# A change to a kernel

A Trainium2 kernel in raw Bass. Each change is traced through the code before it is run; then its result is given, and at the end why.

## The inputs

The reference program's inputs, by name, type and shape:

~~~text
x: float32 [2, 1024, 256]
ctx_1024: float32 [2, 154, 256]
mask_BxS2_bf1: bool [2, 154]
mask_Bx1xSxS2_bk1: bool [2, 1, 1024, 154]
g_xattn: float32 [4]
g_ffn: float32 [4]
L0_xattn_Wq: float32 [256, 256]
L0_xattn_Wk: float32 [256, 256]
L0_xattn_Wv: float32 [256, 256]
L0_xattn_Wo: float32 [256, 256]
L0_ffn_router_w: float32 [8, 256]
L0_ffn_w1: float32 [8, 256, 1024]
L0_ffn_w2: float32 [8, 1024, 256]
L1_xattn_Wq: float32 [256, 256]
L1_xattn_bq: float32 [256]
L1_xattn_Wkv: float32 [256, 512]
L1_xattn_bkv: float32 [512]
L1_xattn_Wo: float32 [256, 256]
L1_xattn_bo: float32 [256]
L1_ffn_g1: float32 [256]
L1_ffn_w_qkv: float32 [256, 768]
L1_ffn_w_o: float32 [256, 256]
L1_ffn_g2: float32 [256]
L1_ffn_w_router: float32 [256, 8]
L1_ffn_w1: float32 [8, 256, 512]
L1_ffn_w2: float32 [8, 512, 256]
L2_ffn_router_w: float32 [8, 256]
L2_ffn_w1: float32 [8, 256, 1024]
L2_ffn_w2: float32 [8, 1024, 256]
L3_xattn_Wq: float32 [256, 256]
L3_xattn_bq: float32 [256]
L3_xattn_Wk: float32 [256, 256]
L3_xattn_bk: float32 [256]
L3_xattn_Wv: float32 [256, 256]
L3_xattn_bv: float32 [256]
L3_xattn_Wo: float32 [256, 256]
L3_xattn_bo: float32 [256]
L3_ffn_W1: float32 [4, 256, 1024]
L3_ffn_b1: float32 [4, 1024]
L3_ffn_W2: float32 [4, 1024, 256]
L3_ffn_b2: float32 [4, 256]
L3_ffn_Wg: float32 [256, 4]
L3_ffn_bg: float32 [4]
~~~

## The kernel

This version passes the check below. Parts that the changes do not touch are left out, as marked.

~~~python
from contextlib import ExitStack
import numpy as np
import concourse.bass as bass
from concourse import mybir
ALU = mybir.AluOpType
ACT = mybir.ActivationFunctionType
F32 = mybir.dt.float32
BF16 = mybir.dt.bfloat16
I32 = mybir.dt.int32
U8 = mybir.dt.uint8
AX_X = mybir.AxisListType.X
P = 128
B = 2
S = 1024
# ... lines 15 to 20 left out
NT = T // P
TPB = S // P
# ... lines 23 to 36 left out
        self.n_exp, self.ks, self.n_tiles, self.stride = n_exp, ks, n_tiles, stride
# ... lines 38 to 44 left out
    def next(self):
        self.total += 1
        return self.total + self.earlier
    def turn(self, i, per):
        self.first, self.earlier, self.per = self.total, i * per, per
# ... lines 50 to 94 left out
def build(nc, a, out):
# ... lines 96 to 103 left out
    def at(sem, n):
        return begun[sem] + n
    def advance(*grown):
        for sem, n in grown:
            begun[sem] += n
    dve_step = semaphore("dve_step")
    chosen = semaphore("chosen")
    cleared = semaphore("cleared")
    counted = semaphore("counted")
# ... lines 113 to 117 left out
    exps_made = semaphore("exps_made")
# ... lines 119 to 121 left out
    kept_made = semaphore("kept_made")
    loaded = semaphore("loaded")
    logits = semaphore("logits")
# ... lines 125 to 127 left out
    pe_out = semaphore("pe_out")
# ... lines 129 to 155 left out
    tables_in = semaphore("tables_in")
    member = semaphore("member")
    membership_kept = semaphore("membership_kept")
    placed = semaphore("placed")
    place_out = semaphore("place_out")
# ... lines 161 to 188 left out
    def sbuf(name, shape, dt=F32):
        named[name] = named.get(name, 0) + 1
        return nc.sbuf_tensor(name + (str(named[name]) if named[name] > 1 else ""), shape, dt)
    with ctx:
        ps = ctx.enter_context(nc.psum_tensor("banks", [P, 8, 512], F32))
# ... lines 194 to 210 left out
        def prepare():
            with ExitStack() as own:
                def tmp(name, shape, dt=F32):
                    return own.enter_context(sbuf(name, shape, dt))
# ... lines 215 to 262 left out
            advance((loaded, 16 * 8), (x_loaded, 16), (pe_out, 3), (cst, 1), (cleared, 1), (filled, 16 * -(-SLOT_TILES // NT)))
        def normalise(src, dst, mean, eps, gcol=None, also=None):
            with nc.Block() as block:
                @block.vector
                def _(dve):
# ... lines 268 to 276 left out
                    if mean:
                        nc.vector.tensor_scalar(nrm[:, 0, :], mv[:, :, 1], eps, None, ALU.add).then_inc(dve_step, 1)
                        dve.wait_ge(dve_step, at(dve_step, step.next()))
                    else:
                        nc.vector.tensor_tensor(nrm[:, 1, :], mv[:, :, 0], mv[:, :, 0], ALU.mult).then_inc(dve_step, 1)
                        dve.wait_ge(dve_step, at(dve_step, step.next()))
                        nc.vector.scalar_tensor_tensor(nrm[:, 0, :], mv[:, :, 1], eps, nrm[:, 1, :], ALU.add, ALU.add).then_inc(dve_step, 1)
# ... lines 284 to 295 left out
                    advance((dve_step, step.total))
# ... lines 297 to 321 left out
            advance((var_ready, 1), (std_ready, 1), (row_ready, NT), (pe_out, NT // 2), (evac, NT // 2))
        def load_weights(pairs, meanwhile=None):
# ... lines 324 to 334 left out
            advance((loaded, 16 * len(pairs)))
        def transpose_weights(pairs):
# ... lines 337 to 348 left out
                def _(act):
                    for n, (dst, src) in enumerate(pairs):
                        for ki in range(KD):
                            act.wait_ge(pe_out, at(pe_out, 2 * n + ki + 1))
                            nc.scalar.copy(dst[:, ki, :], ps[:, (n % 4) * 2 + ki, 0:D]).then_inc(evac, 1)
# ... lines 354 to 360 stand in the diff
                    flat = CT[:, :, :, :].rearrange("p k b l -> p k (b l)")
                    for ch in range(ch_n):
                        if ch >= 2:
                            pe.wait_ge(evac, at(evac, ch - 1))
                        for bank, w, bias in ((ch % 2, wkA, bkA), (2 + ch % 2, wkB, bkB)):
# ... lines 366 to 388 left out
                def _(dve):
                    step = Steps()
                    for ch in range(ch_n):
                        dve.wait_ge(pe_out, at(pe_out, ch + 1))
                        src = ps[:, ch % 2, 0:B * L].rearrange("p (b l) -> p b l", b=B)
                        if cosk is not None:
# ... lines 395 to 400 left out
                            nc.vector.tensor_tensor(kr[:, 0], kr[:, 0], kr[:, 1], ALU.add).then_inc(dve_step, 1)
# ... lines 402 to 415 left out
                    advance((dve_step, step.total))
            advance((pe_out, ch_n), (evac, ch_n), (v_out, 2 * B))
        def attention0():
            with ExitStack() as own:
                def tmp(name, shape, dt=F32):
                    return own.enter_context(sbuf(name, shape, dt))
# ... lines 422 to 425 left out
                with ExitStack() as own2:
                    R = [own2.enter_context(sbuf(f"a0r{i}", [P, KD, D], F32)) for i in range(4)]
# ... lines 428 to 431 left out
                keys_values(KB, VM, VT, 8, hm8, float(D) ** -0.5, wk, wv)
# ... lines 433 to 449 left out
                advance((pe_out, 8))
# ... lines 451 to 459 left out
                for b in range(B):
                    with nc.Block() as block:
# ... lines 462 to 484 left out
                        def _(dve):
# ... lines 486 to 502 left out
                            advance((dve_step, step.total))
# ... lines 504 to 513 left out
                        def _(act):
                            for u, rows, m, hh in units:
                                act.wait_ge(max_ready, at(max_ready, u + 1))
                                nc.scalar.activation(EX[0:rows, u, :].rearrange("p (n q) -> p n q", n=2), ps[0:rows, 2 * (u % 2):2 * (u % 2) + 2, :],
                                                         ACT.Exp, bias=nm[0:rows, u:u + 1], accum_out=sm[0:rows, u:u + 1]).then_inc(probs, 1)
                    advance((scores_made, H + NG), (max_ready, H + NG), (probs, H + NG), (v_scaled, 1), (pv, 8), (sums_copied, 8),
                            *((s_, 256) for s_ in heads_stored))
                project_out(wo, None, tg[:, 0:1])
        def route(mode, n_exp, wr, gate, plan, bias=None, capacity=None):
            R = n_exp * NT
            ks, n_tiles = plan.ks, plan.n_tiles
            with ExitStack() as own:
                def tmp(name, shape, dt=F32):
                    return own.enter_context(sbuf("r_" + name, shape, dt))
                pr = tmp("pr", [P, n_exp, NT])
                w = tmp("w", [P, n_exp, NT])
                oh = [tmp(f"oh{i}", [P, n_exp, NT]) for i in range(2)]
                m = tmp("m", [P, 8, NT])
                ohT = [tmp(f"ohT{i}", [P, P]) for i in range(2)]
# ... lines 533 to 539 stand in the diff
                firstof, earlier, sameexp, before, through, first_tile, tile_rows, spare = plan.tables
                begun_tiles = tmp("begun_tiles", [P, SLOT_TILES])
                place = tmp("place", [P, 2, NT])
                def bc(v):
                    return v.unsqueeze(1).broadcast_to([P, n_exp, NT])
                def by_tile(v):
                    return v.rearrange("p e c -> p c e")
                with nc.Block() as block:
                    @block.tensor
                    def _(pe):
# ... lines 550 to 557 left out
                        if mode == "first":
                            pe.wait_ge(tables_in, at(tables_in, 128))
                            for i in range(2):
                                pe.wait_ge(chosen, at(chosen, i + 1))
                                nc.tensor.transpose(ps[:, 1 + i, 0:P], oh[i][:, :, :].rearrange("p e c -> p (e c)"), ident[:, :]).then_inc(pe_out, 1)
                            for i in range(2):
                                pe.wait_ge(counted, at(counted, i + 1))
                                nc.tensor.matmul(ps[:, 3 + i, 0:1], earlier[:, :], cs[i][:, P - 1:P], start=True, stop=True).then_inc(pe_out, 1)
                            for i in range(2):
                                pe.wait_ge(kept_made, at(kept_made, i + 1))
                                nc.tensor.transpose(ps[:, 5 + i, 0:P], keep[i][:, :], ident[:, :]).then_inc(pe_out, 1)
                        if mode == "best":
# ... lines 570 to 579 stand in the diff
                        if mode == "top2" or mode == "top1":
                            pe.wait_ge(tables_in, at(tables_in, 128))
                        pe.wait_ge(placed, at(placed, 1))
                        nc.tensor.transpose(ps[0:R, 7, 0:P], taken[:, :, :].rearrange("p e c -> p (e c)"), ident[:, :]).then_inc(place_out, 1)
                        pe.wait_ge(placed, at(placed, 2))
                        nc.tensor.matmul(ps[0:R, 7, P:P + 1], earlier[0:R, 0:R], cs[0][0:R, P - 1:P], start=True, stop=True)
                        nc.tensor.matmul(ps[0:R, 7, P + 1:P + 2], sameexp[0:R, 0:R], cs[0][0:R, P - 1:P], start=True, stop=True).then_inc(place_out, 1)
                        pe.wait_ge(placed, at(placed, 3))
                        nc.tensor.matmul(ps[0:R, 7, P + 2:P + 3], before[0:R, 0:R], col[0:R, 2:3], start=True, stop=True)
                        nc.tensor.matmul(ps[0:R, 7, P + 3:P + 4], through[0:R, 0:R], col[0:R, 2:3], start=True, stop=True).then_inc(place_out, 1)
                        pe.wait_ge(placed, at(placed, 4))
                        nc.tensor.transpose(ps[:, 7, 0:R], cs[1][0:R, :], ident[0:R, 0:R])
                        nc.tensor.matmul(ps[0:1, 7, 256:256 + n_tiles], first_tile[0:R, 0:1], begun_tiles[0:R, 0:n_tiles],
                                         start=True, stop=True).then_inc(place_out, 1)
                    @block.scalar
                    def _(act):
                        act.wait_ge(logits, at(logits, 1))
                        nc.scalar.activation(pr[:, :, :], pr[:, :, :], ACT.Exp).then_inc(exps_made, 1)
                    @block.vector
                    def _(dve):
# ... lines 600 to 605 left out
                        nc.vector.tensor_tensor(pr[:, :, :], pr[:, :, :], bc(m[:, 0, :]), ALU.subtract).then_inc(logits, 1)
                        dve.wait_ge(exps_made, at(exps_made, 1))
                        nc.vector.tensor_reduce(m[:, 0, :], by_tile(pr[:, :, :]), AX_X, ALU.add).then_inc(dve_step, 1)
# ... lines 609 to 613 left out
                        dve.wait_ge(tables_in, at(tables_in, 128))
                        for i in range(ks):
                            nc.vector.tensor_reduce(m[:, 2 + i, :], by_tile(pr[:, :, :]), AX_X, ALU.max).then_inc(dve_step, 1)
                            dve.wait_ge(dve_step, at(dve_step, step.next()))
                            nc.vector.tensor_tensor(w[:, :, :], pr[:, :, :], bc(m[:, 2 + i, :]), ALU.is_equal).then_inc(dve_step, 1)
# ... lines 619 to 623 left out
                            ins = nc.vector.tensor_tensor(oh[i][:, :, :], w[:, :, :], bc(m[:, 4, :]), ALU.is_equal)
                            ins.then_inc(dve_step, 1)
                            dve.wait_ge(dve_step, at(dve_step, step.next()))
                            if i == 0 and ks == 2:
                                nc.vector.scalar_tensor_tensor(pr[:, :, :], oh[0][:, :, :], -2.0, pr[:, :, :], ALU.mult, ALU.add).then_inc(dve_step, 1)
                                dve.wait_ge(dve_step, at(dve_step, step.next()))
                        if mode == "top1":
                            nc.vector.tensor_scalar(G[:, :, :], oh[0][:, :, :], gate, None, ALU.mult).then_inc(dve_step, 1)
                            dve.wait_ge(dve_step, at(dve_step, step.next()))
                        if mode in ("first", "top2"):
                            eps = 1e-9 if mode == "top2" else 0.0
                            nc.vector.scalar_tensor_tensor(m[:, 5, :], m[:, 2, :], eps, m[:, 3, :], ALU.add, ALU.add).then_inc(dve_step, 1)
# ... lines 636 to 642 left out
                        if mode == "first":
                            nc.vector.engine_nop().then_inc(chosen, 2)
                            for i in range(2):
# ... lines 646 to 648 left out
                                nc.vector.tensor_tensor_scan(cs[i][:, :], ones[:, 0:P], ohT[i][:, :], 0.0, ALU.mult, ALU.add).then_inc(counted, 1)
                            for i in range(2):
                                dve.wait_ge(counted, at(counted, i + 1))
                                dve.wait_ge(pe_out, at(pe_out, 4 + i))
                                nc.vector.tensor_scalar(cs[i][:, :], cs[i][:, :], ps[:, 3 + i, 0:1], float(capacity), ALU.add, ALU.is_le).then_inc(dve_step, 1)
                                dve.wait_ge(dve_step, at(dve_step, step.next()))
                                nc.vector.tensor_tensor(keep[i][:, :], cs[i][:, :], ohT[i][:, :], ALU.mult).then_inc(kept_made, 1)
# ... lines 656 to 658 left out
                        if mode in ("first", "top2", "best"):
                            dst = w if mode == "best" else G
# ... lines 661 to 663 left out
                            nc.vector.tensor_tensor(dst[:, :, :], part[:, :, :], taken[:, :, :], ALU.add).then_inc(dve_step, 1)
                            dve.wait_ge(dve_step, at(dve_step, step.next()))
                        if mode == "best":
                            nc.vector.engine_nop().then_inc(chosen, 1)
                            gT = ohT[0]
                            dve.wait_ge(pe_out, at(pe_out, 2))
# ... lines 670 to 695 stand in the diff
                            dve.wait_ge(dve_step, at(dve_step, step.next()))
# ... lines 697 to 703 stand in the diff
                        dve.wait_ge(place_out, at(place_out, 1))
                        nc.vector.tensor_copy(ohT[0][0:R, :], ps[0:R, 7, 0:P]).then_inc(dve_step, 1)
                        dve.wait_ge(dve_step, at(dve_step, step.next()))
                        nc.vector.tensor_tensor_scan(cs[0][0:R, :], ones[0:R, 0:P], ohT[0][0:R, :], 0.0, ALU.mult, ALU.add).then_inc(placed, 1)
                        dve.wait_ge(place_out, at(place_out, 2))
                        nc.vector.tensor_copy(col[0:R, 3:5], ps[0:R, 7, P:P + 2]).then_inc(dve_step, 1)
                        dve.wait_ge(dve_step, at(dve_step, step.next()))
                        nc.vector.tensor_scalar(ohT[1][0:R, 0:NT], tile_rows[0:R, 0:NT], col[0:R, 4:5], None, ALU.is_lt, ALU.add,
                                                accum_out=col[0:R, 2:3]).then_inc(placed, 1)
                        dve.wait_ge(place_out, at(place_out, 3))
                        nc.vector.tensor_copy(col[0:R, 5:7], ps[0:R, 7, P + 2:P + 4]).then_inc(dve_step, 1)
                        dve.wait_ge(dve_step, at(dve_step, step.next()))
                        nc.vector.tensor_scalar(cs[1][0:R, :], cs[0][0:R, :], col[0:R, 3:4], col[0:R, 5:6], ALU.add, ALU.add)
                        nc.vector.tensor_scalar(begun_tiles[0:R, 0:n_tiles], tile_rows[0:R, 0:n_tiles], col[0:R, 6:7], None, ALU.is_ge).then_inc(placed, 1)
                        dve.wait_ge(place_out, at(place_out, 4))
                        nc.vector.tensor_scalar(plan.offset[0:1, :], ps[0:1, 7, 256:256 + n_tiles], float(n_exp - 1), float(plan.stride), ALU.min, ALU.mult)
                        nc.vector.tensor_tensor(taken[:, :, :], taken[:, :, :], ps[:, 7, 0:R].rearrange("p (e c) -> p e c", e=n_exp), ALU.mult).then_inc(dve_step, 1)
                        dve.wait_ge(dve_step, at(dve_step, step.next()))
                        for i in range(ks):
                            nc.vector.tensor_tensor(part[:, :, :], taken[:, :, :], oh[i][:, :, :], ALU.mult)
                            nc.vector.tensor_tensor(w[:, :, :], G[:, :, :], oh[i][:, :, :], ALU.mult).then_inc(dve_step, 1)
                            dve.wait_ge(dve_step, at(dve_step, step.next()))
# ... lines 726 to 741 stand in the diff
                ("first_tile", [P, 1]), ("tile_rows", [P, SLOT_TILES]), ("spare", [P, 2, NT]))]
            w1 = tmp("w1", [P, n_exp, KD, ff])
            w2 = tmp("w2", [P, n_exp, ff // P, D])
            bs = None if b1d is None else tmp("bs", [1, n_exp, KD * ff])
            with nc.Block() as block:
                @block.sync
                def _(sp):
                    for table, source in zip(tables, (a["firstof"].rearrange("p (e c) -> p e c", e=E8), a["earlier"], a["sameexp"],
                                                      a["experts_before"], a["experts_through"], a["first_tile"], a["tile_rows"],
                                                      a["spare"].rearrange("p (i c) -> p i c", i=2))):
                        sp.dma_start(table[...], source).then_inc(tables_in, 16)
# ... lines 753 to 761 left out
        def experts(ff, weights, func, plan, rows, gcol=None):
            n_exp, ks, n_tiles, stride = plan.n_exp, plan.ks, plan.n_tiles, plan.stride
            fc = ff // P
            put, result = a["expert_rows"], a["expert_results"][0:n_tiles * P, :]
            with ExitStack() as own:
                def tmp(name, shape, dt=F32):
                    return own.enter_context(sbuf("e_" + name, shape, dt))
# ... lines 769 to 778 left out
                with nc.Block() as block:
                    @block.gpsimd
                    def _(pool):
                        for c in range(NT):
                            for i in range(ks):
                                nc.gpsimd.indirect_dma_start(put, bass.IndirectOffsetOnAxis(ap=plan.to[:, i, c:c + 1], axis=0),
                                                             rows[:, c, :], None).then_inc(rows_put, 16)
                        pool.wait_ge(rows_put, at(rows_put, 16 * ks * NT))
                n_loaded = 16 * (2 * n_exp + (2 if bs is not None else 0))
                advance((rows_put, 16 * ks * NT))
# ... lines 789 to 932 left out
                with nc.Block() as block:
# ... lines 934 to 940 left out
                    def _(dve):
                        step = Steps()
                        for g in range(NT // 4):
                            dve.wait_ge(rows_in[g], at(rows_in[g], 64 * ks))
# ... lines 945 to 953 left out
                def tmp(name, shape, dt=F32):
                    return own.enter_context(sbuf(name, shape, dt))
# ... lines 956 to 1004 left out
                def tmp(nm_, shape, dt=F32):
                    return own.enter_context(sbuf(name + nm_, shape, dt))
# ... lines 1007 to 1023 left out
        def attention1():
            with ExitStack() as own:
                def tmp(name, shape, dt=F32):
                    return own.enter_context(sbuf("a1" + name, shape, dt))
# ... lines 1028 to 1047 left out
                with nc.Block() as block:
                    @block.vector
                    def _(dve):
# ... lines 1051 to 1056 left out
                        nc.vector.tensor_scalar(mf[:, :], mf[:, :], -1.0, 3e38, ALU.add, ALU.mult).then_inc(cst, 1)
# ... lines 1058 to 1064 left out
                def tmp(name, shape, dt=F32):
                    return own.enter_context(sbuf("a3" + name, shape, dt))
# ... lines 1067 to 1079 left out
        def bf16_parts(items):
            with ExitStack() as own:
                def tmp(name, shape, dt=F32):
                    return own.enter_context(sbuf("p_" + name, shape, dt))
                F = tmp("F", [P, 2, 512])
                turned2 = tmp("turned", [P, 2, 512])
                R = tmp("R", [P, 3, 512])
                PB = tmp("PB", [P, 4, 3, 512], BF16)
                n_items = len(items)
                with nc.Block() as block:
# ... lines 1090 to 1106 left out
                    def _(dve):
                        step = Steps()
                        def project(i):
# ... lines 1110 to 1122 left out
                            nc.vector.tensor_tensor(F[:, i % 2, 0:n], turned2[:, 0, 0:n], turned2[:, 1, 0:n], ALU.add).then_inc(f_ready, 1)
# ... lines 1124 to 1139 left out
                        advance((dve_step, step.total))
# ... lines 1141 to 1154 left out
                    def _(sp):
                        for i, (_, n, ch, col, _, _, _, _, parts, _) in enumerate(items):
                            sp.wait_ge(parts_ready, at(parts_ready, i + 1))
                            sp.dma_start(parts.rearrange("(i r) t -> r i t", i=3)[ch * P:(ch + 1) * P, :, col:col + n],
# ... lines 1159 to 1161 left out
                advance((pe_out, n_items), (f_ready, n_items), (first_cast, n_items), (rest_ready, n_items), (second_cast, n_items),
                        (parts_ready, n_items), *((parts_stored[j], 16 * len(range(j, n_items, 4))) for j in range(4)))
        def attention_by_heads(name, nk, causal, values, mask=None, mask_row=None):
            kts = [(t * P, min(P, nk - t * P)) for t in range(-(-nk // P))]
            if causal is not None:
                by_query = [[(j, half * 512, min(512, (j + 1) * P - half * 512), 0)] for j in range(TPB) for half in range(1 + j // 4)]
                by_key = [(t, q0, min(S - q0, 512)) for t in range(TPB) for q0 in range(t * P, S, 512)]
                at_block = {t: sum(TPB - u for u in range(t)) for t in range(TPB)}
                n_blocks = at_block[TPB - 1] + 1
            else:
                per = 512 // nk
                by_query = [[(j, 0, nk, (j - j0) * nk) for j in range(j0, min(j0 + per, TPB))] for j0 in range(0, TPB, per)]
                by_key = [(t, q0, 512) for t in range(len(kts)) for q0 in range(0, S, 512)]
                at_block = {t: TPB * t for t in range(len(kts))}
                n_blocks = TPB * len(kts)
            n1, n2 = len(by_query), len(by_key)
            groups = [[(t, max(QW * g, t * P) if causal is not None else QW * g) for t in range(len(kts))
                       if causal is None or t * P < QW * (g + 1)] for g in range(4)]
            rounds = [[(g, t, q0, QW * (g + 1) - q0, n == len(groups[g]) - 1) for g in range(4) if n < len(groups[g])
                       for t, q0 in [groups[g][n]]] for n in range(max(map(len, groups)))]
# ... lines 1182 to 1185 left out
            with ExitStack() as own:
                def tmp(nm_, shape, dt=F32):
                    return own.enter_context(sbuf(name + nm_, shape, dt))
                QS = [tmp(f"QS{i}", [P, T], BF16) for i in range(2)]
                KS = [tmp(f"KS{i}", [P, B * nk], BF16) for i in range(2)]
                PT = [tmp(f"PT{i}", [P, n_blocks, P]) for i in range(2)]
# ... lines 1192 to 1228 left out
                advance((cleared, 2), (cst, 4), (loaded, 64 if mask_row is not None else 0))
                with nc.Block() as block:
# ... lines 1231 to 1248 left out
                    def _(pe):
                        def step(h, par, turn, b, find, make, add, store):
                            u = 2 * h + b
                            def maxima(i):
# ... lines 1253 to 1264 left out
                                for j, k0, n, col in by_query[i]:
                                    diagonal = causal is not None and k0 + n == (j + 1) * P
                                    ins = nc.tensor.matmul(bank[:, col:col + n], q[:, b * S + j * P:b * S + (j + 1) * P],
                                                           k[:, b * nk + k0:b * nk + k0 + n], start=(mask is None),
                                                           stop=not diagonal and (mask is None or j == by_query[i][-1][0]), skip_group_check=(mask is not None))
                                    if diagonal:
                                        ins = nc.tensor.matmul(bank[:, n - P:n], identb[:, :], causal, start=False, stop=True)
                                ins.then_inc(by_query_out, 1)
                            ub, upar = (b + 1) % 2, (par + 1) % 2 if b == 0 else par
                            def turn_maxima():
                                pe.wait_ge(split_ready, at(split_ready, u))
                                for j in range(TPB):
                                    ins = nc.tensor.matmul(ps[0:3, MAXIMA + j // 4, (j % 4) * P:(j % 4 + 1) * P], N3[:, ub, j, :], identb[:, :],
                                                           start=True, stop=True)
                                ins.then_inc(max_turned, 1)
                            def probabilities(i):
# ... lines 1281 to 1285 left out
                                t, q0, n = by_key[i]
                                k0, kn = kts[t]
                                bank = ps[0:kn, BY_KEY + (ub * n2 + i) % 2, :]
                                diagonal = causal is not None and q0 == t * P
                                ins = nc.tensor.matmul(bank[:, 0:n], k[:, ub * nk + k0:ub * nk + k0 + kn], q[:, ub * S + q0:ub * S + q0 + n],
                                                       start=True, stop=not diagonal and mask is None)
                                if diagonal:
                                    ins = nc.tensor.matmul(bank[:, 0:P], causal, identb[:, :], start=False, stop=True)
                                if mask is not None:
                                    for j in range(n // P):
                                        ins = nc.tensor.matmul(bank[:, j * P:(j + 1) * P], mask[:, ub * TPB + q0 // P + j, k0:k0 + kn], identb[:, :],
                                                               start=False, stop=(j == n // P - 1))
                                ins.then_inc(by_key_out, 1)
                            def sums(i):
                                if i == 0:
                                    pe.wait_ge(exp_made, at(exp_made, (u - 1) * n2))
                                    pe.wait_ge(values_in, at(values_in, u - 1))
                                    if not isinstance(u, int) or u > 3:
# ... lines 1304 to 1312 stand in the diff
                            ops = [("f", i, (i + .5) / n1) for i in range(n1) if find]
                            ops += [("m", i, .5 + .5 * (i + .5) / n2 if causal is None else .3 + .7 * (i + .5) / n2) for i in range(n2) if make]
                            ops += [("t", 0, .45 if causal is None else .25)] if make else []
                            ops += [("a", i, (i + .6) / len(rounds)) for i in range(len(rounds)) if add]
                            for kind, i, _ in sorted(ops, key=lambda o: o[2]):
# ... lines 1318 to 1327 left out
                    def _(dve):
                        def step(h, par, turn, b, find, make, add, store):
                            u = 2 * h + b
                            if make:
                                if not isinstance(u, int) or u > 2:
                                    dve.wait_ge(sums_out, at(sums_out, u - 2))
                                ub = (b + 1) % 2
                                for dst, src in values(h - 1 if b == 0 else h, ub, Vh[ub]):
                                    ins = nc.vector.tensor_copy(dst, src)
                                ins.then_inc(values_in, 1)
                            if find:
# ... lines 1339 to 1346 left out
                                m = (5 if causal is not None else 4) * u
                                if causal is not None:
# ... lines 1349 to 1362 left out
                    def _(act):
                        def step(h, par, turn, b, find, make, add, store):
                            u = 2 * h + b
                            ub, upar = (b + 1) % 2, (par + 1) % 2 if b == 0 else par
                            if store:
                                act.wait_ge(sums_out, at(sums_out, u - 2))
                                if not isinstance(u, int) or u > 4:
                                    act.wait_ge(result_stored[ub], at(result_stored[ub], 16 * (h - 2 if b == 0 else h - 1)))
                                nc.scalar.copy(SB[ub][:, :], ps[0:SR, SUMS + ub, 0:QW]).then_inc(sums_copied, 1)
                            if not make:
                                return
                            act.wait_ge(max_turned, at(max_turned, u))
                            nc.scalar.copy(QS[upar][0:3, ub * S:(ub + 1) * S],
                                           ps[0:3, MAXIMA:MAXIMA + 2, :].rearrange("p n q -> p (n q)")).then_inc(max_stacked, 1)
# ... lines 1377 to 1386 stand in the diff
                    def _(pool):
                        def step(h, par, turn, b, find, make, add, store):
                            u = 2 * h + b
                            if store and b == 0:
                                pool.wait_ge(by_key_out, at(by_key_out, (u - 2) * n2))
                                nc.gpsimd.tensor_tensor(QS[par][0:3, :], zeros, zeros, ALU.add).then_inc(stack_zero[par], 1)
                            if store:
                                ub = (b + 1) % 2
                                pool.wait_ge(sums_copied, at(sums_copied, u - 2))
                                v = h - 2 if b == 0 else h - 1
                                nc.gpsimd.dma_start(a["attended"][bass.ds((2 * v + ub) * P, SR), :], SB[ub][:, :]).then_inc(result_stored[ub], 16)
# ... lines 1398 to 1404 left out
                advance((by_query_out, U * n1), (max_found, U * n1), (max_step, (5 if causal is not None else 4) * U), (split_ready, U), (max_turned, U), (max_stacked, U),
                        (by_key_out, U * n2), (exp_made, U * n2), (sums_out, U), (sums_copied, U), (values_in, U),
                        *((s, 16 * len(pairs) * 2 * H // 2) for s in stack_in), *((s, H // 2 + 1) for s in stack_zero), *((s, 16 * H) for s in result_stored))
        def project_out(wo, bo, gate, Z=None):
            with ExitStack() as own:
                def tmp(name, shape, dt=F32):
                    return own.enter_context(sbuf("o_" + name, shape, dt))
# ... lines 1412 to 1419 left out
                with nc.Block() as block:
# ... lines 1421 to 1452 left out
                    def _(dve):
# ... lines 1454 to 1468 left out
                        for c in range(NT):
                            dve.wait_ge(y_out, at(y_out, c + 1))
                            y = ps[:, c % 4, 0:D]
                            if Z is not None:
                                nc.vector.tensor_tensor(Z[:, c, :], y, Z[:, c, :], ALU.add).then_inc(x_used, 1)
                            else:
                                nc.vector.scalar_tensor_tensor(X[:, c, :], y, gate, X[:, c, :], ALU.mult, ALU.add).then_inc(x_used, 1)
            advance((sums_loaded, 16), (recip_made, 6), (recip_stored, 16), (loaded, 32), (pe_out, 8), (divided, 8), (y_out, NT), (x_used, NT),
                    (att_in[0], 128), (att_in[1], 128))
        def block1():
            with ExitStack() as own:
                def tmp(name, shape, dt=F32):
                    return own.enter_context(sbuf(name, shape, dt))
# ... lines 1482 to 1484 left out
                with ExitStack() as own2:
# ... lines 1486 to 1503 left out
                    advance((pe_out, 1))
# ... lines 1505 to 1511 left out
                route("best", E8, wr, tg[:, 5:6], plan, capacity=CAPACITY1)
                with nc.Block() as block:
                    @block.vector
                    def _(dve):
                        for c in range(NT):
                            nc.vector.scalar_tensor_tensor(X[:, c, :], Z[:, c, :], tg[:, 5:6], X[:, c, :], ALU.mult, ALU.add)
                experts(512, weights, ACT.Relu, plan, rows, gc[:, 1, :])
        def self_attention(Z):
            with ExitStack() as own:
                def tmp(name, shape, dt=F32):
                    return own.enter_context(sbuf("s_" + name, shape, dt))
                wo = tmp("wo", [P, KD, D])
                causal = tmp("causal", [P, P])
                causalb = tmp("causalb", [P, P], BF16)
                V = tmp("V", [P, NT, D])
                with ExitStack() as own2:
# ... lines 1528 to 1533 left out
                    load_weights([(w[:, :, :], a["L1_ffn_w_qkv"].rearrange("(k p) d -> p k d", p=P)),
                                  (wo[:, :, :], a["L1_ffn_w_o"].rearrange("(k p) d -> p k d", p=P)),
                                  (cos[:, :], a["cos2"]), (sin[:, :], a["sin2"]), (causal[:, :], a["causal"])])
                    with nc.Block() as block:
                        @block.vector
                        def _(dve):
                            swap_pairs(nc.vector, wx[:, :, :], w[:, :, 0:2 * D])
                            nc.vector.tensor_copy(causalb[:, :], causal[:, :])
# ... lines 1542 to 1565 left out
                def tmp(name, shape, dt=F32):
                    return own.enter_context(sbuf(name, shape, dt))
# ... lines 1568 to 1577 left out
                def tmp(name, shape, dt=F32):
                    return own.enter_context(sbuf(name, shape, dt))
# ... lines 1580 to 1590 left out
        def alignment():
# ... lines 1592 to 1599 left out
            with ExitStack() as own:
                def tmp(name, shape, dt=F32):
                    return own.enter_context(sbuf("t_" + name, shape, dt))
# ... lines 1603 to 1605 left out
                R = tmp("R", [LN, 4, W + 1])
# ... lines 1607 to 1610 left out
                with ExitStack() as own2:
# ... lines 1612 to 1616 left out
                    with nc.Block() as block:
# ... lines 1618 to 1643 left out
                        def _(dve):
# ... lines 1645 to 1648 left out
                            for m, (b, r, n) in enumerate(outs):
# ... lines 1650 to 1653 left out
                                nc.vector.tensor_scalar(DD[0:rows, m % 4, :], ps[0:rows, m, :], aa[0:rows, r * B + b:r * B + b + 1], 0.0,
                                                            ALU.add, ALU.max).then_inc(dist2, 1)
# ... lines 1656 to 1673 left out
                with nc.Block() as block:
                    @block.vector
                    def _(dve):
                        dve.sem_inc(row_free, 3)
                        step = Steps()
                        with dve.Fori(0, NF // 8) as t:
                            step.turn(t, 8)
                            for q8 in range(8):
# ... lines 1682 to 1686 left out
                                nc.vector.tensor_tensor_scan(R[:, q, 1:W + 1], M[:, q, :],
                                                                 CD[:, bass.ds(t * 8 + q8, 1), :].rearrange("p s w -> p (s w)"),
                                                                 R[:, q, 0:1], ALU.min, ALU.add).then_inc(row_made, 1)
# ... lines 1690 to 1693 left out
                        nc.vector.tensor_scalar(CC[:, :, :], CC[:, :, :], 0.0, 2.0, ALU.is_gt, ALU.mult).then_inc(dve_step, 1)
                        dve.wait_ge(dve_step, at(dve_step, step.next()))
                        nc.vector.scalar_tensor_tensor(CC[:, :, :], CC[:, :, :], -1.0, NL[:, :, 1:W + 1], ALU.add, ALU.mult).then_inc(dve_step, 1)
# ... lines 1697 to 1723 left out
                    def _(pool):
# ... lines 1725 to 1732 left out
                        def keep(m, s, slot):
# ... lines 1734 to 1744 left out
                with nc.Block() as block:
# ... lines 1746 to 1766 left out
                    def _(dve):
# ... lines 1768 to 1771 left out
                        for c in range(NT):
                            dve.wait_ge(pe_out, at(pe_out, c + 1))
                            nc.vector.scalar_tensor_tensor(X[:, c, :], ps[:, c % 8, 0:D], tg[:, 2:3], X[:, c, :], ALU.mult, ALU.add).then_inc(x_used, 1)
# ... lines 1775 to 1815 left out
~~~

## The check

Each version is built for the chip and then run in the instruction-level simulator with its race detector on. The run must end, and the outputs must be finite and agree with the reference within bounds. A version can fail by a data race, a semaphore race, a deadlock, NaN or inf, wrong values, a read of memory that it has not written, or a refusal by the build. The simulator fills memory that was never written with NaN and refuses most reads of bytes that still belong to an earlier tile. The race detector takes semaphore waits and drains, with what follows from them, as order. Queue order serves between TensorE's matmuls and transposes, except in the row-tile case below; on another engine it does not order a compute instruction's write after an earlier compute instruction's read, whatever the distance. It also counts as data races, when nothing orders them, two engines on one PSUM bank and 32-partition quadrant, reads included; two matmuls from different row tiles of one tiling mode into one bank and quadrant; and two Pool instructions in which different Q7 cores both read or both write the same 16 partitions, the cores being counted from each operand's start partition. A wait on an engine's compute instruction covers its earlier compute instructions. Most reads of SBUF or PSUM bytes last written under another tensor's name are refused, padding included.

## Change 1, to the kernel above

~~~diff
--- before.py
+++ after.py
@@ -354,7 +354,6 @@
             advance((pe_out, 2 * len(pairs)), (evac, 2 * len(pairs)))
         def keys_values(KB, VM, VT, heads, mask, scale, wkA, wv, wkB=None, bkA=None, bkB=None, bv=None, cosk=None, sink=None, kr=None):
             ch_n = H // heads
-            n_ps = B * 2
             with nc.Block() as block:
                 @block.tensor
                 def _(pe):
@@ -533,7 +532,8 @@
                 cs = [tmp(f"cs{i}", [P, P]) for i in range(2)]
                 keep = [tmp(f"keep{i}", [P, P]) for i in range(2)]
                 col = tmp("col", [P, 8])
-                thr = tmp("thr", [P, 4], I32)
+                thr = tmp("thr", [P, 5], I32)
+                reached = tmp("reached", [P, 4])
                 G = tmp("G", [P, n_exp, NT])
                 taken = tmp("taken", [P, n_exp, NT])
                 part = tmp("part", [P, n_exp, NT])
@@ -570,10 +570,10 @@
                             pe.wait_ge(tables_in, at(tables_in, 128))
                             pe.wait_ge(chosen, at(chosen, 1))
                             nc.tensor.transpose(ps[:, 1, 0:P], w[:, :, :].rearrange("p e c -> p (e c)"), ident[:, :]).then_inc(pe_out, 1)
-                            for i in range(31):
+                            for i in range(16):
                                 pe.wait_ge(counted, at(counted, i + 1))
-                                nc.tensor.matmul(ps[:, 2 + i % 2, 0:1], sameexp[:, :], col[:, 0:1], start=True, stop=True).then_inc(pe_out, 1)
-                            pe.wait_ge(counted, at(counted, 32))
+                                nc.tensor.matmul(ps[:, 2 + i % 2, 0:3], sameexp[:, :], col[:, 5:8], start=True, stop=True).then_inc(pe_out, 1)
+                            pe.wait_ge(counted, at(counted, 17))
                             nc.tensor.matmul(ps[:, 4, 0:1], earlier[:, :], cs[0][:, P - 1:P], start=True, stop=True).then_inc(pe_out, 1)
                             pe.wait_ge(kept_made, at(kept_made, 1))
                             nc.tensor.transpose(ps[:, 5, 0:P], keep[0][:, :], ident[:, :]).then_inc(pe_out, 1)
@@ -670,26 +670,33 @@
                             nc.vector.memset(thr[:, 0:1], 0)
                             nc.vector.tensor_copy(gT[:, :], ps[:, 1, 0:P]).then_inc(dve_step, 1)
                             dve.wait_ge(dve_step, at(dve_step, step.next()))
-                            for i in range(30):
-                                bit = 1 << (29 - i)
-                                nc.vector.tensor_scalar(thr[:, 1:2], thr[:, 0:1], bit, None, ALU.bitwise_or).then_inc(dve_step, 1)
+                            for i in range(15):
+                                low = 1 << (28 - 2 * i)
+                                for n in range(3):
+                                    ins = nc.vector.tensor_scalar(thr[:, 2 + n:3 + n], thr[:, 0:1], (n + 1) * low, None, ALU.bitwise_or)
+                                ins.then_inc(dve_step, 1)
                                 dve.wait_ge(dve_step, at(dve_step, step.next()))
-                                nc.vector.tensor_scalar(cs[1][:, :], gT[:, :], thr[:, 1:2].bitcast(F32), None, ALU.is_ge, ALU.add,
-                                                            accum_out=col[:, 0:1]).then_inc(counted, 1)
+                                for n in range(3):
+                                    ins = nc.vector.tensor_scalar(cs[1][:, :], gT[:, :], thr[:, 2 + n:3 + n].bitcast(F32), None, ALU.is_ge, ALU.add,
+                                                                  accum_out=col[:, 5 + n:6 + n])
+                                ins.then_inc(counted, 1)
                                 dve.wait_ge(pe_out, at(pe_out, 3 + i))
-                                nc.vector.tensor_scalar(thr[:, 2:3], ps[:, 2 + i % 2, 0:1], float(capacity), float(bit), ALU.is_ge, ALU.mult).then_inc(dve_step, 1)
+                                nc.vector.tensor_scalar(reached[:, 0:3], ps[:, 2 + i % 2, 0:3], float(capacity), None, ALU.is_ge, ALU.add,
+                                                        accum_out=reached[:, 3:4]).then_inc(dve_step, 1)
                                 dve.wait_ge(dve_step, at(dve_step, step.next()))
-                                nc.vector.tensor_tensor(thr[:, 0:1], thr[:, 0:1], thr[:, 2:3], ALU.bitwise_or).then_inc(dve_step, 1)
+                                nc.vector.tensor_scalar(thr[:, 1:2], reached[:, 3:4], float(low), None, ALU.mult).then_inc(dve_step, 1)
+                                dve.wait_ge(dve_step, at(dve_step, step.next()))
+                                nc.vector.tensor_tensor(thr[:, 0:1], thr[:, 0:1], thr[:, 1:2], ALU.bitwise_or).then_inc(dve_step, 1)
                                 dve.wait_ge(dve_step, at(dve_step, step.next()))
                             t32 = thr[:, 0:1].bitcast(F32)
-                            nc.vector.tensor_scalar(keep[1][:, :], gT[:, :], t32, None, ALU.is_gt, ALU.add, accum_out=col[:, 0:1]).then_inc(counted, 1)
+                            nc.vector.tensor_scalar(keep[1][:, :], gT[:, :], t32, None, ALU.is_gt, ALU.add, accum_out=col[:, 5:6]).then_inc(counted, 1)
                             nc.vector.tensor_scalar(ohT[1][:, :], gT[:, :], t32, None, ALU.is_equal).then_inc(dve_step, 1)
                             dve.wait_ge(dve_step, at(dve_step, step.next()))
                             nc.vector.tensor_tensor_scan(cs[0][:, :], ones[:, 0:P], ohT[1][:, :], 0.0, ALU.mult, ALU.add).then_inc(counted, 1)
-                            dve.wait_ge(pe_out, at(pe_out, 33))
-                            nc.vector.tensor_scalar(col[:, 1:2], ps[:, 2, 0:1], -1.0, float(capacity), ALU.mult, ALU.add).then_inc(dve_step, 1)
-                            dve.wait_ge(dve_step, at(dve_step, step.next()))
-                            dve.wait_ge(pe_out, at(pe_out, 34))
+                            dve.wait_ge(pe_out, at(pe_out, 18))
+                            nc.vector.tensor_scalar(col[:, 1:2], ps[:, 3, 0:1], -1.0, float(capacity), ALU.mult, ALU.add).then_inc(dve_step, 1)
+                            dve.wait_ge(dve_step, at(dve_step, step.next()))
+                            dve.wait_ge(pe_out, at(pe_out, 19))
                             nc.vector.tensor_scalar(cs[1][:, :], cs[0][:, :], ps[:, 4, 0:1], col[:, 1:2], ALU.add, ALU.is_le).then_inc(dve_step, 1)
                             dve.wait_ge(dve_step, at(dve_step, step.next()))
                             nc.vector.tensor_tensor(cs[1][:, :], cs[1][:, :], ohT[1][:, :], ALU.mult).then_inc(dve_step, 1)
@@ -697,7 +704,7 @@
                             nc.vector.tensor_tensor(cs[1][:, :], cs[1][:, :], keep[1][:, :], ALU.add).then_inc(dve_step, 1)
                             dve.wait_ge(dve_step, at(dve_step, step.next()))
                             nc.vector.tensor_tensor(keep[0][:, :], cs[1][:, :], gT[:, :], ALU.mult).then_inc(kept_made, 1)
-                            dve.wait_ge(pe_out, at(pe_out, 35))
+                            dve.wait_ge(pe_out, at(pe_out, 20))
                             nc.vector.tensor_scalar(G[:, :, :], ps[:, 5, 0:P].rearrange("p (e c) -> p e c", e=n_exp), gate, None, ALU.mult).then_inc(dve_step, 1)
                             dve.wait_ge(dve_step, at(dve_step, step.next()))
                         nc.vector.tensor_scalar(taken[:, :, :], G[:, :, :], 0.0, None, ALU.not_equal).then_inc(placed, 1)
@@ -726,16 +733,16 @@
                             nc.vector.tensor_reduce(place[:, i, :], by_tile(part[:, :, :]), AX_X, ALU.add)
                             nc.vector.tensor_reduce(plan.weight[:, i, :], by_tile(w[:, :, :]), AX_X, ALU.add).then_inc(dve_step, 1)
                             dve.wait_ge(dve_step, at(dve_step, step.next()))
-                        at_ = place[:, 0:ks, :]
-                        nc.vector.scalar_tensor_tensor(spare[:, 0:ks, :], at_, 0.0, spare[:, 0:ks, :], ALU.is_equal, ALU.mult).then_inc(dve_step, 1)
+                        place_of = place[:, 0:ks, :]
+                        nc.vector.scalar_tensor_tensor(spare[:, 0:ks, :], place_of, 0.0, spare[:, 0:ks, :], ALU.is_equal, ALU.mult).then_inc(dve_step, 1)
                         dve.wait_ge(dve_step, at(dve_step, step.next()))
-                        nc.vector.scalar_tensor_tensor(spare[:, 0:ks, :], at_, -1.0, spare[:, 0:ks, :], ALU.add, ALU.add).then_inc(dve_step, 1)
+                        nc.vector.scalar_tensor_tensor(spare[:, 0:ks, :], place_of, -1.0, spare[:, 0:ks, :], ALU.add, ALU.add).then_inc(dve_step, 1)
                         dve.wait_ge(dve_step, at(dve_step, step.next()))
                         nc.vector.tensor_copy(plan.to[:, 0:ks, :], spare[:, 0:ks, :])
                         nc.vector.tensor_scalar(plan.back[:, 0:ks, :], spare[:, 0:ks, :], float(n_tiles * P - 1), None, ALU.min).then_inc(dve_step, 1)
                         dve.wait_ge(dve_step, at(dve_step, step.next()))
                         advance((dve_step, step.total))
-            advance((tables_in, 128), (logits, 1), (exps_made, 1), (pe_out, {"first": 7, "best": 35}.get(mode, 1)), (chosen, {"first": 2, "best": 1}.get(mode, 0)), (counted, {"first": 2, "best": 32}.get(mode, 0)), (kept_made, {"first": 2, "best": 1}.get(mode, 0)), (placed, 4), (place_out, 4))
+            advance((tables_in, 128), (logits, 1), (exps_made, 1), (pe_out, {"first": 7, "best": 20}.get(mode, 1)), (chosen, {"first": 2, "best": 1}.get(mode, 0)), (counted, {"first": 2, "best": 17}.get(mode, 0)), (kept_made, {"first": 2, "best": 1}.get(mode, 0)), (placed, 4), (place_out, 4))
         def load_experts(tmp, n_exp, ff, w1d, w2d, b1d=None, b2d=None):
             tables = [tmp("t_" + name, shape) for name, shape in (
                 ("firstof", [P, E8, NT]), ("earlier", [P, P]), ("sameexp", [P, P]), ("before", [P, P]), ("through", [P, P]),
@@ -1304,9 +1311,9 @@
                                         pe.wait_ge(sums_copied, at(sums_copied, u - 3))
                                 for g, t, q0, n, last in rounds[i]:
                                     kn = kts[t][1]
-                                    block_ = at_block[t] + (q0 // P - t if causal is not None else q0 // P)
+                                    first_block = at_block[t] + (q0 // P - t if causal is not None else q0 // P)
                                     ins = nc.tensor.matmul(ps[32 * g:32 * g + VW, SUMS + b, q0 % QW:q0 % QW + n], Vh[b][0:kn, t, :],
-                                                           PT[b][0:kn, block_:block_ + n // P, :].rearrange("p c q -> p (c q)"),
+                                                           PT[b][0:kn, first_block:first_block + n // P, :].rearrange("p c q -> p (c q)"),
                                                            start=(i == 0), stop=last)
                                 if i == len(rounds) - 1:
                                     ins.then_inc(sums_out, 1)
@@ -1377,10 +1384,10 @@
                             for i, (t, q0, n) in enumerate(by_key):
                                 act.wait_ge(by_key_out, at(by_key_out, (u - 1) * n2 + i + 1))
                                 kn = kts[t][1]
-                                block_ = at_block[t] + (q0 // P - t if causal is not None else q0 // P)
+                                first_block = at_block[t] + (q0 // P - t if causal is not None else q0 // P)
                                 if i == 0 and (not isinstance(u, int) or u > 2):
                                     act.wait_ge(sums_out, at(sums_out, u - 2))
-                                nc.scalar.activation(PT[ub][0:kn, block_:block_ + n // P, :].rearrange("p c q -> p (c q)"),
+                                nc.scalar.activation(PT[ub][0:kn, first_block:first_block + n // P, :].rearrange("p c q -> p (c q)"),
                                                      ps[0:kn, BY_KEY + (ub * n2 + i) % 2, 0:n], ACT.Exp).then_inc(exp_made, 1)
                         by_heads(act.Fori, step)
                     @block.gpsimd
~~~

### Trace

1. The diff, hunk by hunk.
 - `keys_values`: the local `n_ps = B * 2` goes.
 - `route` tiles: `thr` grows from 4 to 5 int32 columns; a new fp32 tile `reached` [P, 4] appears.
 - PE, "best": 31 one-column matmuls become 16 three-column ones, rhs `col[:, 5:8]`, banks 2 and 3; the last `counted` wait is 17.
 - DVE, "best": 30 one-bit rounds become 15 two-bit rounds. Touched: `thr`, `cs[1]`, `col[:, 5:8]`, `reached`, and the semaphores `counted`, `pe_out`, `dve_step`. The tail reads bank 3 and waits for 18, 19 and 20.
 - End of `route`: `at_` becomes `place_of`; `advance` uses 20 for `pe_out` and 17 for `counted`.
 - `attention_by_heads`: `block_` becomes `first_block` in `sums` and in the activation loop.

2. Names. Is any old name still used? Both printed uses of `at_` and both of each `block_` are renamed. `n_ps` appears in no printed line of `keys_values`, but lines 366 to 388 and 402 to 415 are left out, so a use there cannot be excluded from the page. The printed advance spells `(v_out, 2 * B)` without it.

3. Search arithmetic. `low = 1 << (28 - 2 * i)`. For i=0, low is 2^28 and the candidates are thr|2^28, thr|2^29 and thr|3·2^28. For i=7, low is 2^14; for i=14, low is 1 and the candidates add 1, 2 and 3. Bits 29 to 0 are covered once each, as with the old `1 << (29 - i)`. The largest candidate is 0x3FFFFFFF, a finite float just under 2, so no compare meets a NaN pattern.
 Counts fall as the threshold rises, so the number of candidates with count at least `capacity` (0 to 3) is exactly the two-bit digit. `reached[:, 3:4]` is that sum and `reached[:, 3:4] * low` is the digit in place: at most 3·2^28, a two-bit value times a power of two, exact in fp32 and in the int32 output. The OR into `thr[:, 0:1]` touches bits still zero and is raw-bit; the Trainium skill states that bitwise ops pass 32-bit lanes exactly. The threshold matches the old one.

4. Semaphore counts. The transpose of `w` brings `pe_out` to 2, since `dve.wait_ge(pe_out, at(pe_out, 2))` precedes the copy of bank 1. Round i=0: DVE brings `counted` to 1, PE waits for 1, its matmul gives `pe_out` 3, DVE waits for 3+0. Round 7: `counted` 8, `pe_out` 10. Round 14: `counted` 15, `pe_out` 17.
 After the loop the `is_gt` op makes `counted` 16; PE trip i=15 waits for 16 and gives 18. The scan makes `counted` 17; the `earlier` matmul gives 19. `kept_made` 1 then leads to the transpose, 20. DVE waits 18, 19, 20 in that order, each after its own increment that PE needs. No cycle appears, and `advance` with 20 and 17 agrees.

5. Banks. Does DVE read the right one after the loop? 2 + 15 % 2 = 3, and the line reads `ps[:, 3, 0:1]`, column 0, whose rhs is `col[:, 5:6]`, the `is_gt` count. Correct.
 Can PE write a bank being read? Matmul i+1 goes to the other bank and waits for `counted` i+2, which DVE reaches only after `dve_step` confirmed the read in round i. Matmul 15 writes bank 3, last read in round 13. During the tail read of bank 3, PE may write bank 4. No shared bank is open.

6. `col`. Matmul 15 reads columns 5 to 7; 6 and 7 hold round 14's counts, written values, and their products land in unused columns. Does DVE overwrite `col[:, 5:8]` while PE reads? Round i+1 writes it after `pe_out` 3+i, and the `is_gt` op follows the wait for 17. `col[:, 1:2]` is separate. The later copy into `col[0:R, 5:7]` stands behind `place_out` 3, long after `pe_out` 18.

7. `thr` and `reached`. Round i writes `thr[:, 2:5]` in three instructions to different columns, reading column 0; the last increments `dve_step`, and a wait on it covers the first two. The three compares read these columns after that wait. Round i+1 rewrites them after `pe_out` 3+i, which PE gave after `counted` i+1, hence after all three compares. `thr[:, 1:2]` is written before it is read, with a wait between. `thr[:, 0:1]` is zeroed by the memset, covered by the wait after the `gT` copy, and rewritten only after the OR readers are waited for. `reached[:, 0:3]` and its accumulator column are distinct; the next round's write follows the wait on its reader.

8. Scratch output. The three compares all write `cs[1][:, :]` with no wait between them. Is this a data race? It is write after write on one engine: none of the three reads `cs[1]`, and none reads `col[:, 5:8]`. The check's words on non-TensorE queues name a write after an earlier read, and there is no such pair here. The Trainium skill describes the Vector queue as strict FIFO and says that a DRAIN follows each op, the next not starting until the pipe empties, while denying that this makes a read after write safe. Chip data cannot differ either: those bytes are never read before `cs[1]` is rewritten after the wait for 19. Whether the detector counts overlapping same-queue writes is not fully settled by the printed text, which says that waits and drains are order; this stays the open risk.
 The accumulators go to columns 5, 6 and 7, so no sum is overwritten.

9. The write to `cs[1]` in round i+1 against round i: ordered by the path `counted`, matmul, `pe_out`. The tail's rewrite of `cs[1]` comes after `pe_out` 17 to 19. `keep[1]` is read after `counted` 16 was passed by PE and returned as 18.

10. Legality. `col[:, 5:8]` as moving operand is fp32 with three columns, inside the 8-wide tile; `ps[:, 2 + i % 2, 0:3]` is inside one bank. A tensor_scalar with one PSUM input and an fp32 accumulator uses the same operator form as the earlier compare. Immediates up to 3·2^28 fit int32. Growth is 20 bytes before padding, so no space sum is needed.

11. Weighing. Arithmetic, counts, banks and liveness close. The riskiest new access is the triple write of `cs[1]`; the line that limits it is `ins.then_inc(counted, 1)`, which covers all three before anything depends on them, with only write after write inside the group. A data race there is the main alternative, and an unseen `n_ps` use a small one. The forecast is a pass.

Verdict before the run: it passes the check (chance of passing: 69 in 100).

### Result

The version failed with a data race.

~~~text
RaceCondition: Single-core race (core 0)
WRITE(r_cs12) without proper synchronization with prior op WRITE(r_cs12) which is DVE instruction #1888, but this WRITE is only synchronized with DVE instructions through #1887.
Prior Instruction I-8703 : DVE TensorScalarPtr wait:S[dve_step]>=119 out=[dt.float32@r_cs12_set:[[128, 128], [1, 128]], dt.float32@r_col2_set+5:[[8, 128], [1, 1]]] in=[dt.float32@r_ohT02_set:[[128, 128], [1, 128]], dt.float32@r_thr2_set+2:[[5, 128], [1, 1]]] op0=AluOpType.is_ge reverse0=False op1=AluOpType.add reverse1=False apply_transpose=False is_tensor_scalar_addr=False is_scalar_tensor_tensor=False is_tensor_tensor_scan=False negate_second_output=False 
Current Instruction I-8704 : DVE TensorScalarPtr out=[dt.float32@r_cs12_set:[[128, 128], [1, 128]], dt.float32@r_col2_set+6:[[8, 128], [1, 1]]] in=[dt.float32@r_ohT02_set:[[128, 128], [1, 128]], dt.float32@r_thr2_set+3:[[5, 128], [1, 1]]] op0=AluOpType.is_ge reverse0=False op1=AluOpType.add reverse1=False apply_transpose=False is_tensor_scalar_addr=False is_scalar_tensor_tensor=False is_tensor_tensor_scan=False negate_second_output=False 
~~~

## Why change 1 failed

Another version passed the same check. Against the failing version:

~~~diff
--- before.py
+++ after.py
@@ -677,7 +677,7 @@
                                 ins.then_inc(dve_step, 1)
                                 dve.wait_ge(dve_step, at(dve_step, step.next()))
                                 for n in range(3):
-                                    ins = nc.vector.tensor_scalar(cs[1][:, :], gT[:, :], thr[:, 2 + n:3 + n].bitcast(F32), None, ALU.is_ge, ALU.add,
+                                    ins = nc.vector.tensor_scalar((cs[0], cs[1], keep[0])[n][:, :], gT[:, :], thr[:, 2 + n:3 + n].bitcast(F32), None, ALU.is_ge, ALU.add,
                                                                   accum_out=col[:, 5 + n:6 + n])
                                 ins.then_inc(counted, 1)
                                 dve.wait_ge(pe_out, at(pe_out, 3 + i))
~~~

The rule comes from the check and the message: waits and drains give order, and on an engine other than TensorE queue order alone does not order two writes of the same bytes. The new loop `for n in range(3):` issues three compares that all write `cs[1][:, :]`, and only the last carries `ins.then_inc(counted, 1)`. No wait stands between them. The message names the first pair: I-8703 (n=0, scalar `r_thr2_set+2`, sum into `r_col2_set+5`) and I-8704 (n=1, `+3` and `+6`). Both write `r_cs12`, and the second is synchronized only through DVE #1887 while the first is #1888. The n=1 and n=2 pair has the same form; it is not in the message.

The repair writes `(cs[0], cs[1], keep[0])[n][:, :]`, three different tiles, so no overlap is left inside a group. That removes the race. Between rounds the `counted` to `pe_out` path orders reuse.

In the old loop one compare per round wrote `cs[1]`, and the wait on `pe_out` protected the next.

On a chip the bytes of these compares are never read: `cs[1]` is rewritten after the wait for `pe_out` 19, and the sums go to separate columns. By the code, harm is not to be expected and the checker alone objects (not run).

The trace in hindsight. Step 8 found the exact place and let it through. It argued that "the check's words on non-TensorE queues name a write after an earlier read, and there is no such pair here", taking one named case as the whole rule. The same text says the detector takes "semaphore waits and drains, with what follows from them, as order" and grants queue order only to TensorE, so two writes with no wait between them are unordered. The FIFO and the per-op DRAIN of the Trainium skill were weighed against that, although that page itself calls the DRAIN no data-visibility fence and adds that a next op which is not held starts earlier, which step 8 left out when it said that the next op does not start until the pipe empties. The printed loop with one trailing `ins.then_inc(counted, 1)` showed it before the run. Step 8 did keep it as the open risk, and step 11 as the main alternative.

The remark in step 8 that unread bytes cannot differ holds for the chip but is no defence against the detector. The recounted semaphore values 17, 18, 19 and 20, the digit arithmetic and the bank choice stand, and the repaired version leaves them unchanged. Step 2's `n_ps` doubt did not materialise.

To carry over. When one VectorE instruction is unrolled into several that share a scratch output, with the increment and wait only after the last, check the write-after-write pair on the scratch tile: under this check each needs its own bytes (another tile, or columns that do not overlap), or a wait or an explicit drain between, even if the bytes are never read.
